# A change to a kernel

A Trainium2 kernel in raw Bass. Each change is traced through the code before it is run; then its result is given, and at the end why.

## The inputs

From the reference program:

~~~python
kernel_name = 'mk_perceiver_d2_seqx_r2_dd84e4'
~~~

The reference program's inputs, by name, type and shape:

~~~text
x: float32 [1, 512, 512]
ctx_1024: float32 [1, 8192, 512]
pos_BxS2: int32 [1, 8192]
mask_Bx1xSxS2_ik1: int32 [1, 1, 512, 8192]
L0_xattn_Wv: float32 [32, 32]
L0_xattn_Wk: float32 [32, 32]
L0_xattn_Wq: float32 [32, 32]
L0_xattn_Wo: float32 [512, 512]
L0_xattn_bo: float32 [512]
L0_attn_in_proj_w: float32 [512, 2048]
L0_attn_conv_w: float32 [1024, 4]
L0_attn_conv_b: float32 [1024]
L0_attn_x_proj_w: float32 [1024, 64]
L0_attn_dt_proj_w: float32 [32, 1024]
L0_attn_dt_proj_b: float32 [1024]
L0_attn_A_log: float32 [1024, 16]
L0_attn_D: float32 [1024]
L0_attn_out_proj_w: float32 [1024, 512]
L0_attn_ln_g: float32 [512]
L0_attn_ln_b: float32 [512]
L0_ffn_gate_w: float32 [8, 512]
L0_ffn_gate_bias: float32 [8]
L0_ffn_Wu: float32 [8, 2048, 512]
L0_ffn_bu: float32 [8, 2048]
L0_ffn_Wd: float32 [8, 512, 2048]
L0_ffn_bd: float32 [8, 512]
L0_ffn_sWu: float32 [2048, 512]
L0_ffn_sbu: float32 [2048]
L0_ffn_sWd: float32 [512, 2048]
L0_ffn_sbd: float32 [512]
L1_xattn_Wq: float32 [512, 512]
L1_xattn_Wk: float32 [512, 512]
L1_xattn_Wv: float32 [512, 512]
L1_xattn_Wo: float32 [512, 512]
L1_xattn_bo: float32 [512]
L1_attn_slope_rate: float32 [8, 1, 1]
L1_attn_qkvu_w: float32 [2048, 512]
L1_attn_qkvu_b: float32 [2048]
L1_attn_out_w: float32 [512, 512]
L1_attn_out_b: float32 [512]
L1_attn_theta: float32 [8, 1, 64]
L1_ffn_w_qkv: float32 [512, 1536]
L1_ffn_w_o: float32 [512, 512]
L1_ffn_g1: float32 [512]
L1_ffn_b1: float32 [512]
L1_ffn_wg: float32 [512, 8]
L1_ffn_w1: float32 [8, 512, 2048]
L1_ffn_bb1: float32 [8, 2048]
L1_ffn_w2: float32 [8, 2048, 512]
L1_ffn_bb2: float32 [8, 512]
L1_ffn_g2: float32 [512]
L1_ffn_b2: float32 [512]
~~~

## The kernel

This version passes the check below. Parts that the changes do not touch are left out, as marked.

~~~python
from contextlib import ExitStack
import concourse.bass as bass
from concourse import mybir
F32 = mybir.dt.float32
F32R = mybir.dt.float32r
BF16 = mybir.dt.bfloat16
F8 = mybir.dt.float8e4
I32 = mybir.dt.int32
ALU = mybir.AluOpType
ACT = mybir.ActivationFunctionType
AXIS_X = mybir.AxisListType.X
P = 128
T = 512
# ... lines 14 to 38 left out
class Kernel:
# ... lines 40 to 43 left out
        self.ctx = ctx
# ... lines 45 to 54 left out
    def sbuf(self, ctx, name, shape, dt):
        self.ntmp += 1
        return ctx.enter_context(self.nc.sbuf_tensor(f"{name}_{self.ntmp}", shape, dt))
    def sem(self, name, keep=False):
        self.ntmp += 1
        s = self.nc.alloc_semaphore(name=f"{name}_{self.ntmp}")
        if not keep:
            self.live.append(s)
        return s
# ... lines 64 to 303 left out
                    e.wait_ge(s_raw[b], 16 * (s // 2 + 1))
                    if s >= 2:
                        e.wait_ge(s_vmm, VT * (s - 1))
                        e.wait_ge(s_k0[b], 32 * (s // 2))
                    e.tensor_copy(cx[b][0][:], raw[b][:]).then_inc(s_cxhi, 1)
                    e.wait_ge(s_cxhi, s + 1)
                    e.tensor_tensor(cx[b][1][:], raw[b][:], cx[b][0][:].bitcast(F32), ALU.subtract).then_inc(s_cxlo, 1)
                for n, part in enumerate((wk, wv)):
                    e.wait_ge(s_whi, n + 1)
                    e.tensor_tensor(part[1][:], w_in[n][:].bitcast(F32), part[0][:].bitcast(F32), ALU.subtract
                                    ).then_inc(s_wlo, 1)
                    if n == 0:
                        split(0)
                for s in range(STEPS):
                    b = s % 2
                    if s + 1 < STEPS:
                        split(s + 1)
                    e.wait_ge(s_m[b], 16 * (s // 2 + 1))
                    e.tensor_scalar(mask_k[:, s * VT:(s + 1) * VT, :], m_raw[b], 0, -1.0, ALU.is_equal, ALU.mult,
                                    saturate=False).then_inc(s_mask, 1)
                    for m in range(DT):
                        e.wait_ge(s_khi, DT * s + m + 1)
                        e.tensor_tensor(kst[b][1][:, m, :], k.bank(m), kst[b][0][:, m, :].bitcast(F32), ALU.subtract
                                        ).then_inc(s_klo, 1)
                    if s == 1:
                        norm.dve_variance(e, k.x)
                        norm.dve_rows(e, xn, k.x)
                    if s == 2:
                        e.wait_ge(s_m4, 1)
                        e.wait_ge(s_clear, 1)
                        for g in range(4):
                            rows = slice(DH * g, DH * (g + 1))
                            e.tensor_copy(m4[rows, rows], k.bank(7)[rows, rows]).then_inc(s_m4c, 1)
                        norm.dve_turned(e, k.xnT)
        k.block_over()
PAIRS = KT // 2
WAVES = KT // 4
OUT_STEP, OUT_BACK = 18, 42
ROWS_STEP, ROWS_BACK = PAIRS - 3, KT
RECS = 8
REC_STEPS = range(OUT_STEP + 2, OUT_STEP + 2 + RECS)
def wave_step(w):
    return 2 * w + 2
def waves_done(g):
    h, p = divmod(g, PAIRS)
    return WAVES * h + p // 2 + 1
class Banks:
    def __init__(self, banks, first, sums):
        self.bank, self.user_before = {}, {}
        self.free_at, self.used = dict.fromkeys(banks, 0), {n: -3 + j for j, n in enumerate(banks)}
        self.user = dict.fromkeys(banks)
        self._take(("rows", 0), 0, 0, first)
        for b in range(H * KT):
            h, t = divmod(b, KT)
            waves = sums.pe_waves(h)
            if t == 2 * OUT_STEP + 2 and h > 0:
                self._take(("out", h - 1), b, KT * h + OUT_BACK)
            if waves and t == 2 * wave_step(waves[0]) + 2:
                self._take(("sums", h), b, KT * h + 2 * wave_step(waves[-1]) + 6 if h + 1 < H else KT * H + 1)
            if t == 2 * ROWS_STEP + 2 and h + 1 < H:
                self._take(("rows", h + 1), b, KT * h + ROWS_BACK)
            self._take(("block", b), b, 0)
        self._take(("out", H - 1), H * KT, 0)
    def _take(self, user, b, back, n=None):
        if n is None:
            n = min((n for n in self.user if self.free_at[n] <= b), key=lambda n: self.used[n])
        self.bank[user], self.user_before[user] = n, self.user[n]
        self.user[n], self.free_at[n], self.used[n] = user, back, b
class Sums:
    def __init__(self, by_dve, waves, by_dma, last_waves, last_by_dma):
        self.by_dve, self.waves, self.last_waves = by_dve, waves, last_waves
        self.dma_tiles, self.last_dma_tiles = by_dma, last_by_dma
        self.dve_adds = max(0, len(by_dve) - 1)
        self.first_two = 0 if by_dve else 1
        self.pool_adds = len(self.by_pool(0)) - self.first_two
    def pe_waves(self, h):
        return self.waves if h + 1 < H else self.last_waves
    def by_dma(self, h):
        return self.dma_tiles if h + 1 < H else self.last_dma_tiles
    def by_pool(self, h):
        return [p for p in range(PAIRS) if p not in self.by_dve and p not in self.by_dma(h) and p // 2 not in self.pe_waves(h)]
    def pe_done(self, h, w):
        return len(self.waves) * h + self.pe_waves(h).index(w) + 1
    def dma_done(self, h, p):
        return len(self.dma_tiles) * h + self.by_dma(h).index(p) + 1
    def dve_done(self, h, p):
        return self.dve_adds * h + max(1, self.by_dve.index(p))
    def pool_done(self, h, p):
        return self.pool_adds * h + max(1, self.by_pool(h).index(p) + 1 - self.first_two)
class KeptRows:
    def __init__(self, k, ctx, bias, rows):
        self.k, self.bias, self.rows = k, bias, rows
        self.row = k.sbuf(ctx, "out_bias", [P, D], F32)
        self.s_row, self.s_sum, self.s_kept = k.sem("s_out_bias"), k.sem("s_x_biased"), k.sem("s_x_kept")
    def sp_load(self, e):
        e.dma_start(self.row[:], self.bias.partition_broadcast(P)).then_inc(self.s_row, 16)
    def pool(self, e, norm):
        e.wait_ge(self.s_row, 16)
        e.wait_ge(norm.s_rows, TT)
        for i in range(TT):
            e.tensor_tensor(self.k.x[:, i, :], self.k.x[:, i, :], self.row[:], ALU.add).then_inc(self.s_sum, 1)
    def sp_store(self, e):
        e.wait_ge(self.s_sum, TT)
        e.dma_start(self.rows, self.k.x[:]).then_inc(self.s_kept, 16)
    def sp_end(self, e):
        e.wait_ge(self.s_kept, 16)
class Queries:
    def __init__(self, k, ctx):
        self.k = k
        self.dram = [k.dram(f"q_{n}_{k.ntmp}", [D, T]) for n in ("hi", "lo")]
        self.part = [k.sbuf(ctx, f"q_{n}", [P, DT, T], F32R) for n in ("hi", "lo")]
        self.s_mm, self.s_hi, self.s_lo = k.sem("s_q_mm"), k.sem("s_q_hi"), k.sem("s_q_lo")
        self.s_out = k.sem("s_q_stored")
    def pe(self, e, terms):
        for c in range(DT):
            matmuls(e, self.k.bank(2 + c), terms(c)).then_inc(self.s_mm, 1)
    def act(self, e):
        for c in range(DT):
            e.wait_ge(self.s_mm, c + 1)
            e.activation(self.part[0][:, c, :], self.k.bank(2 + c), ACT.Copy).then_inc(self.s_hi, 1)
    def dve(self, e):
        for c in range(DT):
            e.wait_ge(self.s_hi, c + 1)
            e.tensor_tensor(self.part[1][:, c, :], self.k.bank(2 + c), self.part[0][:, c, :].bitcast(F32), ALU.subtract
                            ).then_inc(self.s_lo, 1)
    def sp(self, e):
        for n, done in enumerate((self.s_hi, self.s_lo)):
            e.wait_ge(done, DT)
            e.dma_start(self.dram[n].rearrange("(c p) t -> p c t", p=P), self.part[n][:].bitcast(F32)
                        ).then_inc(self.s_out, 16)
        e.wait_ge(self.s_out, 32)
def cross_attention(k, ctx, q_hi_lo, k_hi_lo, v_heads, wo, w_out, x_rows, comb, scale, masks, attT):
    nc = k.nc
    masked = masks is not None
    rows_m = slice(QROWS, QROWS + 2)
    n_q, n_p = 3, 7 if masked else 16
    kring = 22 if masked else 36
# ... lines 441 to 447 stand in the diff
    v_buf = [k.x[:, j, :] for j in range(4)]
    prob = [k.sbuf(ctx, "prob", [P, 2, T], F32)[:] for _ in range(n_p - 2)] + [k.xnT[:, 0:2, :], k.xnT[:, 2:4, :]]
# ... lines 450 to 456 stand in the diff
    o_sb = k.sbuf(ctx, "o_sb", [P, T], F32)
    s_k = [k.sem("s_k") for _ in range(kring)]
    s_v = [k.sem("s_v") for _ in range(4)]
    s_q = [k.sem("s_q") for _ in range(n_q)]
    s_wo, s_xback = k.sem("s_wo"), k.sem("s_x_back")
    s_sign, s_ring = k.sem("s_lo_sign"), k.sem("s_ring_init")
    s_max, s_red = k.sem("s_max_mm"), k.sem("s_max_reduced")
    s_top, s_topT, s_mhi, s_mlo = k.sem("s_top"), k.sem("s_top_turned"), k.sem("s_m_hi"), k.sem("s_m_lo")
    s_score, s_exp, s_wave = k.sem("s_score"), k.sem("s_exp"), k.sem("s_wave")
    s_pre = k.sem("s_mask_first")
    s_ddve, s_dpool, s_dsum = k.sem("s_den_dve"), k.sem("s_den_pool"), k.sem("s_den_sum")
    s_ddma = k.sem("s_den_dma", keep=True)
    s_merge = k.sem("s_den_merged", keep=True)
    s_osb, s_head, s_att, s_rec = k.sem("s_o_sb"), k.sem("s_head_out"), k.sem("s_att"), k.sem("s_den_rec")
    s_maskT, s_maskq = k.sem("s_mask_turned"), k.sem("s_mask_q_done")
    s_div, s_sumw, s_pesum, s_dhalf = k.sem("s_divided"), k.sem("s_sum_wave"), k.sem("s_pe_sum"), k.sem("s_den_sum_half")
    s_proj, s_xadd = k.sem("s_proj"), k.sem("s_x_added")
    vbank = k.bank(6)
    LAST_SUM = PAIRS - 1 - LEAD
    def chunk_cols(c):
        return slice(c * KC, (c + 1) * KC)
    def bank_of(kind, n):
        return k.bank(banks.bank[kind, n])
    def pe_sums(h):
        return h + 1 if sums.waves else int(h + 1 == H)
    def wait_for_bank(e, kind, n):
        if banks.user_before[kind, n] is None:
            return
        kind, n = banks.user_before[kind, n]
        if kind == "block":
            e.wait_ge(s_exp, n + 1)
        elif kind == "out":
            e.wait_ge(s_dsum, n + 1)
        elif kind == "sums":
            e.wait_ge(s_pesum, pe_sums(n))
        else:
            e.wait_ge(s_mlo, n + 1)
    def max_banks(q):
        return k.psum[:, 2 + 2 * (q % 2):4 + 2 * (q % 2), :].rearrange("p b n -> p (b n)")
    def turned_banks(q):
        return (0, 1) if q % 2 == 0 else (6, 7)
    with nc.Block() as block:
        @block.sync
        def _(e):
            def load_q(h):
                rows = slice(h * DH, (h + 1) * DH)
                if h >= n_q:
                    e.wait_ge(s_score, KT * (h - n_q + 1))
                for g, part in enumerate((0, 1, 0)):
                    e.dma_start(q_stack[h % n_q][g * DH:(g + 1) * DH, :].bitcast(F32), q_hi_lo[part][rows, :]
                                ).then_inc(s_q[h % n_q], 16)
            def load_k(n):
                h, c = divmod(n, NKC)
                rows = slice(h * DH, (h + 1) * DH)
                if n >= kring:
                    e.wait_ge(s_score, 4 * (n - kring) + 4)
                for g, part in enumerate((0, 0, 1)):
                    e.dma_start(k_ring[g * DH:(g + 1) * DH, n % kring, :].bitcast(F32),
                                k_hi_lo[part][rows, chunk_cols(c)]).then_inc(s_k[n % kring], 16)
            def load_v(m):
                if m >= 4:
                    e.wait_ge(s_wave, WAVES * (m - 4) // 4 + WAVES // 4)
                e.dma_start(v_buf[m % 4], v_heads[m // 4][:, m % 4 * T:(m % 4 + 1) * T]).then_inc(s_v[m % 4], 16)
            load_q(0)
            for n in range(kring):
                load_k(n)
            load_q(1)
            for m in range(4):
                load_v(m)
            for n in range(NCH):
                h, c = divmod(n, NKC)
                if n + kring < NCH:
                    load_k(n + kring)
                if c == 1 and h + 2 < H:
                    load_q(h + 2)
                if c % 4 == 1 and 4 <= 4 * h + c // 4 + 3 < 4 * H:
                    load_v(4 * h + c // 4 + 3)
                if c == 3 and h == H - 1:
                    if masked:
                        e.wait_ge(s_red, H * PAIRS)
                    e.dma_start(wo, w_out).then_inc(s_wo, 16)
            e.wait_ge(s_wave, WAVES * H)
            e.dma_start(k.x[:], x_rows).then_inc(s_xback, 16)
            k.clear_old(e)
        @block.tensor
        def _(e):
            def maxima(q):
                h, r = divmod(q, PAIRS)
                c2, i = divmod(r, TT)
                n = NKC * h + 2 * c2
                if r == 0:
                    e.wait_ge(s_q[h % n_q], 48 * (h // n_q + 1))
                if i == 0:
                    e.wait_ge(s_k[n % kring], 48 * (n // kring + 1))
                    e.wait_ge(s_k[(n + 1) % kring], 48 * ((n + 1) // kring + 1))
# ... lines 552 to 573 left out
            def scores(b):
# ... lines 575 to 578 left out
                if b == 0:
                    e.wait_ge(s_ring, kring)
                    if masked:
                        e.wait_ge(s_maskq, PAIRS)
                out = bank_of("block", b)
                if masked and b % 4 == 2:
# ... lines 585 to 587 left out
                if masked and b % 4 != 2:
                    e.matmul(out, k.ident_big[:], masks[1][:, t, :], start=True, stop=False)
                e.matmul(out, k_ring[:, n % kring, kt * P:(kt + 1) * P], q_stack[h % n_q][:],
                         start=not masked, stop=True, skip_group_check=masked and b % 4 == 2).then_inc(s_score, 1)
            def wave(h, w):
# ... lines 593 to 602 left out
                ins.then_inc(s_wave, 1)
                if w in sums.pe_waves(h):
                    sum_wave(h, w)
            def sum_wave(h, w):
                first, last = sums.pe_waves(h)[0], sums.pe_waves(h)[-1]
                if w == first:
                    wait_for_bank(e, "sums", h)
                for n in range(4):
                    t = 4 * w + n
                    ins = e.matmul(bank_of("sums", h)[n * DH:(n + 1) * DH, :], k.ones[:, 0:DH],
                                   prob[(PAIRS * h + t // 2) % n_p][:, t % 2, :], start=w == first, stop=w == last,
                                   skip_group_check=True)
                ins.then_inc(s_sumw, 1)
            def head_out(h):
                out = bank_of("out", h)
                e.wait_ge(s_osb, h + 1)
                wait_for_bank(e, "out", h)
                e.wait_ge(s_merge, 16 * (h + 1))
                if sums.pe_waves(h):
                    e.wait_ge(s_pesum, pe_sums(h))
                    e.matmul(out[3 * DH:4 * DH, :], k.ones[:, 0:DH], den_pe, start=True, stop=True)
                e.matmul(out[0:DH, :], comb, o_sb[:], start=True, stop=True)
                e.matmul(out[DH:2 * DH, :], k.ones[:, 0:DH], den_pool[h % 2][:, 0, :], start=True, stop=True)
                e.matmul(out[2 * DH:3 * DH, :], k.ones[:, 0:DH], den_pool[h % 2][:, 1, :], start=True, stop=True
                         ).then_inc(s_head, 1)
            def waves_after(h, p):
                for w in range(WAVES):
                    if h > 0 and wave_step(w) == p + PAIRS:
                        wave(h - 1, w)
                    elif h < H and wave_step(w) == p:
                        wave(h, w)
            if masked:
                turn_mask(0)
                turn_mask(1)
            for q in range(PAIRS + LEAD):
                if q == PAIRS + 1:
                    max_rows(0)
                maxima(q)
                if masked and q + 2 < PAIRS:
                    turn_mask(q + 2)
            for g in range(H * PAIRS):
                h, p = divmod(g, PAIRS)
                scores(2 * g)
                if g + PAIRS + LEAD < H * PAIRS:
                    maxima(g + PAIRS + LEAD)
                scores(2 * g + 1)
                waves_after(h, p)
                if p == ROWS_STEP and h + 1 < H:
                    max_rows(h + 1)
                if p == OUT_STEP and h > 0:
                    head_out(h - 1)
            waves_after(H, 0)
            e.wait_ge(s_wo, 16)
            e.wait_ge(s_exp, H * KT)
            e.wait_ge(s_red, H * PAIRS)
            e.wait_ge(s_div, DT - 1)
            def project(i):
                matmuls(e, k.bank(2 + i), [(attT[:, c, i * P:(i + 1) * P], wo[:, c, :]) for c in range(DT - 1)],
                        stop=False)
            project(0)
            project(1)
            head_out(H - 1)
            project(2)
            project(3)
            for i in range(TT):
                e.wait_ge(s_div, DT + i)
                e.matmul(k.bank(2 + i), attT[:, DT - 1, i * P:(i + 1) * P], wo[:, DT - 1, :], start=False, stop=True
                         ).then_inc(s_proj, 1)
        @block.scalar
        def _(e):
            def m_hi_rows(h):
                e.wait_ge(s_topT, h + 1)
                e.activation(q_stack[h % n_q][rows_m, :], bank_of("rows", h)[rows_m, :], ACT.Copy).then_inc(s_mhi, 1)
            def tile_free(g):
                if g < n_p:
                    return
                e.wait_ge(s_wave, waves_done(g - n_p))
                h, p = divmod(g - n_p, PAIRS)
                if p // 2 in sums.pe_waves(h):
                    e.wait_ge(s_sumw, sums.pe_done(h, p // 2))
                elif p in sums.by_dve:
                    e.wait_ge(s_ddve, sums.dve_done(h, p))
                elif p in sums.by_dma(h):
                    e.wait_ge(s_ddma, 16 * sums.dma_done(h, p))
                else:
                    e.wait_ge(s_dpool, sums.pool_done(h, p))
            def exponentials(b):
                e.wait_ge(s_score, b + 1)
                if b % 2 == 0:
                    tile_free(b // 2)
                e.activation(prob[b // 2 % n_p][:, b % 2, :], bank_of("block", b), ACT.Exp, scale=scale
                             ).then_inc(s_exp, 1)
            def mask_first(b):
                wait_for_bank(e, "block", b)
                e.activation(bank_of("block", b), masks[1][:, b % KT, :], ACT.Copy, scale=BIG).then_inc(s_pre, 1)
            def take_values(h):
                e.wait_ge(s_wave, WAVES * (h + 1))
                if h > 0:
                    e.wait_ge(s_head, h)
                e.activation(o_sb[:], vbank, ACT.Copy).then_inc(s_osb, 1)
            def take_sums(h):
                if h > 0:
                    e.wait_ge(s_head, h)
                e.wait_ge(s_sumw, sums.pe_done(h, sums.pe_waves(h)[-1]))
                e.activation(den_pe, bank_of("sums", h), ACT.Copy, scale=1.0 / DH).then_inc(s_pesum, 1)
            def head_rows(h):
                g = slice(DH * (h % 4), DH * (h % 4) + DH)
                e.wait_ge(s_head, h + 1)
                out = bank_of("out", h)
                e.activation(attT[g, h // 4, :], out[0:DH, :], ACT.Copy).then_inc(s_att, 1)
                if h % 4 == 0 and h > 0:
                    e.wait_ge(s_div, h // 4)
                e.activation(den4[g, :], out[DH:2 * DH, :], ACT.Copy).then_inc(s_att, 1)
            if masked:
                for q in range(PAIRS):
                    c2, i = divmod(q, TT)
                    a = turned_banks(q)[0]
                    e.wait_ge(s_maskT, q + 1)
                    e.activation(masks[0][:, i, 2 * c2 * KC:2 * (c2 + 1) * KC],
                                 k.psum[:, a:a + 2, :].rearrange("p b n -> p (b n)"), ACT.Copy).then_inc(s_maskq, 1)
            m_hi_rows(0)
            for g in range(H * PAIRS):
                h, p = divmod(g, PAIRS)
                exponentials(2 * g)
                if masked and g % 2 == 0:
                    mask_first(2 * g + 2)
                if p == wave_step(WAVES - 1) - PAIRS + 1 and h > 0:
                    take_values(h - 1)
                if p == PAIRS - 2 and h + 1 < H:
                    m_hi_rows(h + 1)
                exponentials(2 * g + 1)
                if p == OUT_STEP and h > 0:
                    head_rows(h - 1)
                if h + 1 < H and sums.waves and p == wave_step(sums.waves[-1]):
                    take_sums(h)
            take_values(H - 1)
            take_sums(H - 1)
            head_rows(H - 1)
        @block.vector
        def _(e):
            def maxima(q):
                h, r = divmod(q, PAIRS)
                c2, i = divmod(r, TT)
                out = row_max[:, i, c2:c2 + 1]
                e.wait_ge(s_max, q + 1)
                if r == 0 and h > 0:
                    e.wait_ge(s_top, 2 * h)
                if not masked:
                    e.reduce_max(out, max_banks(q), AXIS_X).then_inc(s_red, 1)
                    return
                if h == 0:
                    e.wait_ge(s_maskq, q + 1)
                e.tensor_tensor_reduce(out=max_banks(q), in0=max_banks(q),
                                       in1=masks[0][:, i, 2 * c2 * KC:2 * (c2 + 1) * KC], scale=1.0,
                                       scalar=-3.0e38, op0=ALU.add, op1=ALU.max, accum_out=out).then_inc(s_red, 1)
            def top_of_rows(h):
                e.wait_ge(s_red, PAIRS * (h + 1))
                if h > 0:
                    e.wait_ge(s_topT, h)
                for n in range(2):
                    e.tensor_reduce(top2[:, :, n:n + 1], row_max[:], AXIS_X, ALU.max).then_inc(s_top, 1)
            def m_lo_rows(h):
                e.wait_ge(s_mhi, h + 1)
                m_rows = q_stack[h % n_q][rows_m, :]
                e.scalar_tensor_tensor(out=m_rows, in0=m_rows.bitcast(F32), scalar=lo_sign[rows_m, :],
                                       in1=bank_of("rows", h)[rows_m, :], op0=ALU.mult, op1=ALU.add).then_inc(s_mlo, 1)
            def add_tile(h, j):
                p = sums.by_dve[j + 1]
                den, tile = den_pool[h % 2], prob[(PAIRS * h + p) % n_p]
                e.wait_ge(s_exp, 2 * (PAIRS * h + p) + 2)
                if j == 0:
                    if h >= 2:
                        e.wait_ge(s_head, h - 1)
                    e.tensor_tensor(den[:], prob[PAIRS * h % n_p], tile, ALU.add).then_inc(s_ddve, 1)
                else:
                    e.wait_ge(s_ddve, sums.dve_adds * h + j)
                    e.tensor_tensor(den[:], den[:], tile, ALU.add).then_inc(s_ddve, 1)
            def den_sum(h):
                g = slice(DH * (h % 4), DH * (h % 4) + DH)
                e.wait_ge(s_att, 2 * h + 2)
                out = bank_of("out", h)
                if sums.pe_waves(h):
                    e.tensor_tensor(den4[g, :], den4[g, :], out[3 * DH:4 * DH, :], ALU.add).then_inc(s_dhalf, 1)
                    e.wait_ge(s_dhalf, pe_sums(h))
                e.tensor_tensor(den4[g, :], den4[g, :], out[2 * DH:3 * DH, :], ALU.add).then_inc(s_dsum, 1)
            def reciprocal(g, cols):
                e.wait_ge(s_dsum, 4 * (g + 1))
                e.reciprocal(den4[:, cols], den4[:, cols]).then_inc(s_rec, 1)
            e.wait_ge(s_sign, 2)
            for q in range(PAIRS + LEAD):
                if q == PAIRS + 1:
                    m_lo_rows(0)
                maxima(q)
                if q == PAIRS - 1:
                    top_of_rows(0)
            for g in range(H * PAIRS):
                h, p = divmod(g, PAIRS)
                if g + PAIRS + LEAD < H * PAIRS:
                    maxima(g + PAIRS + LEAD)
                if p == LAST_SUM and h + 1 < H:
                    top_of_rows(h + 1)
                if p == PAIRS - 2 and h + 1 < H:
                    m_lo_rows(h + 1)
                if 3 <= p < 3 + sums.dve_adds:
                    add_tile(h, p - 3)
                if p == OUT_STEP + 1 and h > 0:
                    den_sum(h - 1)
                if h % 4 == 0 and h > 0 and p in REC_STEPS:
                    n = REC_STEPS.index(p)
                    reciprocal(h // 4 - 1, slice(n * T // RECS, (n + 1) * T // RECS))
            den_sum(H - 1)
            for i in range(TT):
                cols = slice(i * P, (i + 1) * P)
                reciprocal(H // 4 - 1, cols)
                e.wait_ge(s_rec, RECS * (H // 4 - 1) + i + 1)
                e.tensor_tensor(attT[:, DT - 1, cols], attT[:, DT - 1, cols], den4[:, cols], ALU.mult).then_inc(s_div, 1)
            e.wait_ge(s_xback, 16)
            for i in range(TT):
                e.wait_ge(s_proj, i + 1)
                e.tensor_tensor(k.x[:, i, :], k.x[:, i, :], k.bank(2 + i), ALU.add).then_inc(s_xadd, 1)
        @block.gpsimd
        def _(e):
            e.memset(lo_sign[rows_m, :], -1.0).then_inc(s_sign, 1)
            e.wait_ge(s_sign, 1)
            e.memset(lo_sign[QROWS:QROWS + 1, :], 0.0).then_inc(s_sign, 1)
            for n in range(kring):
                e.memset(k_ring[rows_m, n, :].bitcast(F32), -1.0).then_inc(s_ring, 1)
            e.wait_ge(s_ring, kring)
# ... lines 831 to 846 stand in the diff
                if p == tiles[1] and not sums.by_dve:
                    if h >= 2:
                        e.wait_ge(s_head, h - 1)
                    e.tensor_tensor(den[:], prob[(PAIRS * h + tiles[0]) % n_p], tile, ALU.add).then_inc(s_dpool, 1)
                    return
                if p == tiles[0]:
                    e.wait_ge(s_ddve, sums.dve_adds * (h + 1))
                else:
                    e.wait_ge(s_dpool, sums.pool_done(h, p) - 1)
                e.tensor_tensor(den[:], den[:], tile, ALU.add).then_inc(s_dpool, 1)
            def divide(g):
                e.wait_ge(s_rec, RECS * (g + 1))
                e.tensor_tensor(attT[:, g, :], attT[:, g, :], den4[:], ALU.mult).then_inc(s_div, 1)
# ... lines 860 to 866 stand in the diff
                    if p in sums.by_dma(h):
                        e.wait_ge(s_exp, 2 * (PAIRS * h + p) + 2)
                        add_by_dma(h, p, tile)
                    elif p in sums.by_pool(h)[sums.first_two:]:
                        add_by_pool(h, p, tile)
            merge(H - 1)
    k.block_over()
def l0_cross(k):
    x_rows = k.dram("x0_kept", [P, TT, D])
    with ExitStack() as outer:
        attT = k.sbuf(outer, "attT", [P, DT, T], F32)
        with ExitStack() as ctx:
            mask_k = k.sbuf(ctx, "mask_k", [P, KT, T], F8)
            comb = k.sbuf(ctx, "comb", [P, DH], F32)
            with ExitStack() as tmp:
                spare = k.sbuf(tmp, "spare", [P, DT, D], F32)
                m4 = k.sbuf(tmp, "m4", [P, P], F32)
                wq = k.sbuf(tmp, "wq", [DH, DH], F32)
                wk = k.sbuf(tmp, "wk", [DH, DH], F32)
                prepare_context(k, mask_k, spare, m4, comb, wq, wk, attT, x_rows)
                q = Queries(k, tmp)
                with k.nc.Block() as block:
                    @block.sync
                    def _(e):
                        q.sp(e)
                        k.clear_old(e)
                    @block.tensor
                    def _(e):
                        q.pe(e, lambda c: [(m4[:], k.xnT[:, c, :])])
                    @block.scalar
                    def _(e):
                        q.act(e)
                    @block.vector
                    def _(e):
                        q.dve(e)
                k.block_over()
            mask_q = k.sbuf(ctx, "mask_q", [P, TT, S2], BF16)
            wo = mask_q[:, 0, 0:2 * DT * D].bitcast(F32).rearrange("p (c n) -> p c n", c=DT)
            cross_attention(k, ctx, q.dram, k.k0, k.i["ctx_heads"], wo,
                            k.i["L0_xattn_WoT"].rearrange("(k p) n -> p k n", p=P),
                            x_rows, comb[:], D ** -0.5, (mask_q, mask_k), attT)
def l1_cross(k):
    x_rows = k.dram("x_kept", [P, TT, D])
    with ExitStack() as outer:
        attT = k.sbuf(outer, "attT", [P, DT, T], F32)
        wo = k.sbuf(outer, "w_out", [P, DT, D], F32)
        with ExitStack() as ctx:
            comb = k.sbuf(ctx, "comb", [P, DH], F32)
            with ExitStack() as tmp:
                wq3 = k.sbuf(tmp, "wq3", [P, DT, H, QROWS], F32)
                wq = k.sbuf(tmp, "wq", [P, DT, D], F32)
                xn = k.sbuf(tmp, "xn", [P, TT, D], F32)
                norm = Norm(k, tmp)
                q = Queries(k, tmp)
                s_wq3, s_wq = k.sem("s_wq3"), k.sem("s_wq")
                kept = KeptRows(k, tmp, k.i["L1_xattn_bo"], x_rows)
                with k.nc.Block() as block:
                    @block.sync
                    def _(e):
                        e.dma_start(wq3[:], k.i["L1_xattn_WqT3"].rearrange("(k p) (h n) -> p k h n", p=P, n=QROWS)
                                    ).then_inc(s_wq3, 16)
                        kept.sp_load(e)
                        kept.sp_store(e)
                        q.sp(e)
                        kept.sp_end(e)
                        k.clear_old(e)
                    @block.gpsimd
                    def _(e):
                        kept.pool(e, norm)
                    @block.vector
                    def _(e):
                        for g in range(4):
                            rows = slice(g * DH, (g + 1) * DH)
                            e.tensor_copy(comb[rows, :], k.ident[rows, rows])
                        norm.dve_variance(e, k.x)
                        norm.dve_rows(e, xn, k.x)
                        norm.dve_turned(e, k.xnT)
                        q.dve(e)
                    @block.scalar
                    def _(e):
# ... lines 947 to 1093 left out
def scan_states(k, u, zs, w, s_half):
# ... lines 1095 to 1104 left out
    with ExitStack() as tmp:
# ... lines 1106 to 1121 left out
        def h(n):
            return db_of(n) if n in by_pool else k.bank(n_da + by_dve.index(n) % n_h)
# ... lines 1124 to 1129 left out
        def c_done(n):
            return (s_cp, by_pool.index(n) + 1) if n in by_pool else (s_cd, by_dve.index(n) + 1)
        with nc.Block() as block:
# ... lines 1133 to 1204 left out
            def _(e):
# ... lines 1206 to 1224 left out
                for n in range(last):
# ... lines 1226 to 1228 left out
                    if n in by_dve and by_dve.index(n) >= n_h:
                        e.wait_ge(s_cd, by_dve.index(n) - n_h + 1)
# ... lines 1231 to 1258 left out
def l0_scan(k):
    nc = k.nc
    out_w = k.i["L0_attn_out_proj_w"].rearrange("(k p) n -> p k n", p=P)
    s_half = k.sem("s_out_half", keep=True)
# ... lines 1263 to 1316 left out
        self.k, self.to, self.w_gate, self.bias_row, self.softmax = k, routes, w_gate, bias_row, softmax
        self.s = k.sbuf(tmp, "scores", [P, TT, E], F32)
        self.before = k.sbuf(tmp, "before", [P, E, E], F32)
# ... lines 1320 to 1537 left out
def sparse_experts(k, ctx, rows, route, bias, up_w, down_w, func, acc, pick, spare):
# ... lines 1539 to 1558 left out
    s_y, s_stored = k.sem("s_y"), [k.sem("s_y_stored", keep=True) for _ in range(2)]
    s_back, s_acc = [k.sem("s_y_back", keep=True) for _ in range(2 * TT)], k.sem("s_acc")
# ... lines 1561 to 1894 left out
        to = Routes(k, outer)
# ... lines 1896 to 2469 left out
def causal_to_routes(k, hh, gain2, x_part, to):
    nc, i = k.nc, k.i
    with ExitStack() as outer:
# ... lines 2473 to 2479 left out
        s_wo, s_small = k.sem("s_ffn_wo", keep=True), k.sem("s_ffn_small", keep=True)
# ... lines 2481 to 2549 left out
        to = Routes(k, outer)
# ... lines 2551 to 2594 left out
    ctx = a["ctx_1024"][0]
# ... lines 2596 to 2643 left out
~~~

## The check

Each version is built for the chip and then run in the instruction-level simulator with its race detector on. The run must end, and the outputs must be finite and agree with the reference within bounds. A version can fail by a data race, a semaphore race, a deadlock, NaN or inf, wrong values, a read of memory that it has not written, or a refusal by the build. The simulator fills memory that was never written with NaN and refuses most reads of bytes that still belong to an earlier tile. The race detector takes semaphore waits and drains, with what follows from them, as order. Queue order serves between TensorE's matmuls and transposes, except in the row-tile case below; on another engine it does not order a compute instruction's write after an earlier compute instruction's read, whatever the distance. It also counts as data races, when nothing orders them, two engines on one PSUM bank and 32-partition quadrant, reads included; two matmuls from different row tiles of one tiling mode into one bank and quadrant; and two Pool instructions in which different Q7 cores both read or both write the same 16 partitions, the cores being counted from each operand's start partition. A wait on an engine's compute instruction covers its earlier compute instructions. Most reads of SBUF or PSUM bytes last written under another tensor's name are refused, padding included.

## Change 1, to the kernel above

~~~diff
--- before.py
+++ after.py
@@ -441,7 +441,7 @@
     if masked:
         sums = Sums([0, 1, 2, 3, 4], [], list(range(5, PAIRS - 2, 3)), [12, 13, 14, 15], [5, 8, 11, 14, 17, 20, 23])
     else:
-        sums = Sums([], [9, 10, 11], [2, 5, 8, 11, 14, 16, 24, 27, 29], [9, 10, 11, 12, 13, 14, 15], [2, 5, 8, 11, 14, 16])
+        sums = Sums([], [9, 10, 11], [2, 5, 8, 11, 14, 17, 24, 27, 30], [9, 10, 11, 12, 13, 14, 15], [2, 5, 8, 11, 14, 17])
     banks = Banks((0, 1, 7), 7, sums)
     q_stack = [k.sbuf(ctx, "q_stack", [QROWS + 2, T], F32R) for _ in range(n_q)]
     k_ring = k.sbuf(ctx, "k_ring", [QROWS + 2, kring, KC], F32R)
@@ -450,7 +450,8 @@
     row_max = k.sbuf(ctx, "row_max", [P, TT, NKC // 2], F32)
     top2 = k.sbuf(ctx, "row_top2", [P, TT, 2], F32)
     den_pool = [k.sbuf(ctx, "den_pool", [P, 2, T], F32) for _ in range(2)]
-    den_dma = k.sbuf(ctx, "den_dma", [P, 2, T], F32)
+    n_dma, merge_step = (1, 1) if masked else (2, 3)
+    den_dma = [k.sbuf(ctx, "den_dma", [P, 2, T], F32) for _ in range(n_dma)]
     den_pe = prob[(PAIRS * (H - 1) + 24) % n_p][:, 0, :] if not sums.waves else k.sbuf(ctx, "den_pe", [P, T], F32)[:]
     den4 = k.sbuf(ctx, "den_of_4_heads", [P, T], F32)
     lo_sign = k.sbuf(ctx, "lo_sign", [QROWS + 2, 1], F32)
@@ -831,16 +832,16 @@
             def merge(h):
                 e.wait_ge(s_dpool, sums.pool_done(h, sums.by_pool(h)[-1]))
                 e.wait_ge(s_ddma, 16 * sums.dma_done(h, sums.by_dma(h)[-1]))
-                e.dma_start(den_pool[h % 2][:], den_dma[:], accum_op=ALU.add).then_inc(s_merge, 16)
+                e.dma_start(den_pool[h % 2][:], den_dma[h % n_dma][:], accum_op=ALU.add).then_inc(s_merge, 16)
             def add_by_dma(h, p, tile):
                 m = sums.by_dma(h).index(p)
                 if m > 0:
                     e.wait_ge(s_ddma, 16 * (sums.dma_done(h, p) - 1))
-                    e.dma_start(den_dma[:], tile, accum_op=ALU.add).then_inc(s_ddma, 16)
+                    e.dma_start(den_dma[h % n_dma][:], tile, accum_op=ALU.add).then_inc(s_ddma, 16)
                 else:
-                    if h > 0:
-                        e.wait_ge(s_merge, 16 * h)
-                    e.dma_start(den_dma[:], tile).then_inc(s_ddma, 16)
+                    if h >= n_dma:
+                        e.wait_ge(s_merge, 16 * (h + 1 - n_dma))
+                    e.dma_start(den_dma[h % n_dma][:], tile).then_inc(s_ddma, 16)
             def add_by_pool(h, p, tile):
                 den, tiles = den_pool[h % 2], sums.by_pool(h)
                 e.wait_ge(s_exp, 2 * (PAIRS * h + p) + 2)
@@ -860,7 +861,7 @@
             for h in range(H):
                 for p in range(PAIRS):
                     tile = prob[(PAIRS * h + p) % n_p]
-                    if p == 1 and h > 0:
+                    if p == merge_step and h > 0:
                         merge(h - 1)
                     if p == PAIRS - 2 and h % 4 == 0 and h > 0:
                         divide(h // 4 - 1)
~~~

### Trace

1. Hunks in order.
   - Unmasked `Sums`: DMA tiles go from `[2,5,8,11,14,16,24,27,29]` to `[2,5,8,11,14,17,24,27,30]`, and for the last head from `...,16` to `...,17`. This moves tiles between Pool adds and DMA adds, with their counts on `s_dpool` and `s_ddma`.
   - `den_dma` becomes a list of `n_dma` buffers, each [P, 2, T] F32: one when masked, two otherwise. `merge_step` is 1 or 3.
   - `merge`: the source becomes `den_dma[h % n_dma]`.
   - `add_by_dma`: the destination is indexed the same way; the first copy of a head waits on `s_merge` at `16 * (h + 1 - n_dma)`, only for `h >= n_dma`.
   - Pool loop: `merge(h - 1)` moves from p = 1 to p = `merge_step`.

2. Sizes. `WAVES = KT // 4` with last waves up to 15 fits WAVES = 16, PAIRS = 32, KT = 64. The constant lines are left out, but 16 waves agree with the masked list `[12, 13, 14, 15]`. In the unmasked call `n_p` is 16. In the masked call n_dma = 1 and merge_step = 1, so the wait is `16 * h` for h >= 1, the buffer index is always 0 and the merge sits at p = 1. That call is unchanged.

3. Tile lists. Waves 9, 10, 11 take p = 18..23. The DMA tiles 2, 5, 8, 11, 14, 17, 24, 27, 30 do not meet them. Pool gets 0, 1, 3, 4, 6, 7, 9, 10, 12, 13, 15, 16, 25, 26, 28, 29, 31: 17 tiles, `first_two` = 1, `pool_adds` = 16. For the last head, waves 9..15 take 18..31, DMA takes six tiles and Pool takes 12. Every p is summed once. `dma_done(h, p)` is 9h + index + 1, so head h ends at 9h + 9, and the last head ends at 9(H-1) + 6, which matches its six DMAs. The counts close.

4. Space. The new buffer costs 2 * 512 * 4 = 4096 bytes per partition. The sizes of the persistent tensors of `Kernel` are left out, so the total cannot be formed. The new buffer is entered in the same `ctx` as its neighbour and is used under its own name.

5. First write of each buffer. Head 0 runs `e.dma_start(den_dma[h % n_dma][:], tile)` at p = 2 as a plain copy into buffer 0; head 1 does the same into buffer 1. Later DMAs of the head accumulate after `e.wait_ge(s_ddma, 16 * (sums.dma_done(h, p) - 1))`. At h = 0, p = 5 that is 16, so the copy has landed. No unwritten bytes are read.

6. Reuse of a buffer. Head 2, p = 2 waits `s_merge` >= 16 * (2 + 1 - 2) = 16, which is merge(0), the last reader of buffer 0. Can merge(1) supply that 16? merge(1) is issued at h = 2, p = 3, after that wait on the same queue. For 1 <= h < H - 1, merge(h) comes after p = 1 of head h + 1, whose `e.wait_ge(s_head, h - 1)` there means `s_head` >= h, and `head_out(h - 1)` waited `s_merge` >= 16h. So up to merge(H - 2) one merge at a time is in flight and `s_merge` is clean there.

7. `den_pool`. At head h >= 2, p = 1 writes `den_pool[h % 2]` after `s_head` >= h - 1, which covers the matmuls of head h - 2, themselves behind its merge. Between p = 1 and p = 3 of head h Pool adds only into `den_pool[h % 2]`, while merge(h - 1) targets the other parity. The delayed merge does not collide.

8. Deadlock. `head_out(h - 1)` sits at p = 18 on PE, and the merge now needs Pool to reach only p = 3 of head h. `tile_free` for tile 30 of head h - 1 is asked at g = 32h + 14; that DMA is issued before Pool enters head h. The slot of tile 17 is asked for at p = 1 of the next head, and its DMA was issued at p = 17. No cycle appears.

9. The order of `s_ddma` across heads. How many of these DMAs can be in flight together? Inside one head every DMA after the first waits for the count of its predecessor, so one is in flight. At the boundary between heads 0 and 1:
   - h = 0, p = 30: waits `s_ddma` >= 128, then issues DMA number 9, an accumulate, which brings 128 to 144.
   - h = 0, p = 31: `add_by_pool`, waiting on `s_exp` and `s_dpool`.
   - h = 1, p = 1: the first Pool add; it waits on `s_exp` and not on `s_head`, as h < 2.
   - h = 1, p = 2: waits `s_exp` >= 2 * 34 + 2 = 70. Since m = 0 and 1 >= 2 is false, no further wait; the copy into buffer 1 is issued with another +16 on `s_ddma`.
   - h = 1, p = 3: `merge(0)` waits `s_ddma` >= 16 * 9 = 144.
   
   Before the change, the merge at p = 1 made that wait ahead of the copy at p = 2. Now the copy goes out first.

10. Does another wait order the p = 2 copy after accumulate 9? Through `s_exp`: ScalarE's exponentials up to g = 34 passed `tile_free` for g - 16 <= 18. Tile 17 is a DMA tile and asks for 16 * 6 = 96; tile 18 belongs to a PE wave. Tile 30 is asked for only at g = 46. The adds at p = 31 and p = 1 involve `s_dpool` and different tiles. Nothing there waits for 144.

11. Does the Pool queue itself order the two completions? The Trainium skill's DMA page says the opposite: each of the 16 engines posts its own +1, and two DMAs in flight that share a semaphore let the later one's early completions fill the earlier one's count. With 128 already reached, accumulate 9 and the copy can contribute any mixture of 16 increments to 144. For example, if fifteen engines have finished accumulate 9 and one has also finished the copy, the wait passes with one engine's sums still unwritten.

12. Consequence. `merge(0)` may read buffer 0 before accumulate 9 has landed there, so a data race on `den_dma[0]` follows from the same ambiguous wait. Its cause is that different increments can meet the wait. Two buffers separate the bytes of the heads, but `s_ddma` is still one semaphore for both. The shape repeats at every head: at h = 2 the only DMA wait is `s_merge` >= 16, about head 0, which says nothing of head 1's tile 30. The head after it, p = 5, waits 144 + 16, which needs both DMAs and is sound.

13. Weighing. Tile counts, reuse of buffers and progress close. The fault is at the first boundary of the unmasked call: `s_ddma` >= 144 can be met by the last accumulate of head 0 or the first copy of head 1, and no wait orders them. It is structural and does not depend on engine timing to be reachable. The forecast is a semaphore race, with the data race on `den_dma` as its secondary face.

Verdict before the run: it fails with a semaphore race (chance of passing: 7 in 100).

### Result

The version failed with a semaphore race.

~~~text
SemaphoreRace: Pool (I-36088) waits for semaphore $107 s_den_dma_544 >= 144, which can be met by Pool (I-36078) (incremented it to 144) and also by Pool (I-36085) (incremented it to 160): on hardware the wait may pass after either.
~~~

## Trying a fix

Steps 9 to 12 found this: `merge(0)` (I-36088) waits for 144 on `s_den_dma_544`, which tile 30's accumulate (I-36078) or head 1's copy (I-36085, to 160) can meet. The copy must first wait for 16 * 9h; one guarded line supplies that, keeping both buffers and `merge_step`.

~~~diff
--- before.py
+++ after.py
@@ -840,4 +840,6 @@
                     e.dma_start(den_dma[h % n_dma][:], tile, accum_op=ALU.add).then_inc(s_ddma, 16)
                 else:
+                    if h > 0:
+                        e.wait_ge(s_ddma, 16 * (sums.dma_done(h, p) - 1))
                     if h >= n_dma:
                         e.wait_ge(s_merge, 16 * (h + 1 - n_dma))
~~~

For a head's first copy `dma_done(h, p) - 1` is 9h, exactly the previous head's last accumulate, so every increment of `s_ddma` follows the ones before it. This also cleans the 144 wait in `tile_free`. The awaited DMA is already issued, so no deadlock arises, and no space or semaphore is added. `s_merge` and `s_dpool` remain ordered. The residual risk is a later fault hidden by the first. Chance of passing: 90 in 100.

The patched version passed the check.

The patched version passed (not run on a chip), which confirms that chaining the copy behind the previous head's last accumulate removes the ambiguity, in `tile_free` too. It adds more order than the bytes need: the two DMAs write different buffers yet no longer overlap across heads. "The copy must first wait" is too strong: a semaphore per buffer would also do. In the masked call the `s_merge` wait already implied the new one.

## Why change 1 failed

The message names the ambiguous wait, and the Trainium skill's DMA page gives the rule behind it: sixteen engines post separate increments, and of two DMAs in flight on one semaphore the later can fill the earlier one's count. Before the change, `merge(h - 1)` at p = 1 waited for the last accumulate, ahead of the copy at p = 2 on the same queue.

A chip could be harmed (not run): the merge may read `den_dma[0]` before part of the last accumulate has landed. The DMA page reports stale reads from this pattern.

The trace in hindsight. Steps 9 to 11 decided it and hold, except that "any mixture" in step 11 is too wide: an engine's increment lands only after that engine's earlier writes, so its increment for the copy follows its own for the accumulate. The example given there, with the increments on different engines, stands. Step 10's recount stands: g = 34 reaches tile 18, and tile 17 asks only for 96. The result settles that no unseen line orders the pair. Not noticed in the trace: the ScalarE wait in `tile_free` for tile 30, met at g = 46, was open to the same mixture. Step 4's space total rested on left-out lines; the failing version got as far as the race detector and the patched version, with the same buffer, passed, so the space suffices.

To carry over. When a buffer written by DMA is doubled and its consumer's wait moves behind the next round's first DMA, check whether both rounds still increment one semaphore. If so, and nothing orders the later DMA's increment after the wait or after the increments that the wait counts, the later DMA can fill the wait's count: give each buffer in flight its own semaphore, or make the next round's first DMA wait for the last one of the round before, at the price of their overlap.
